# A change to a kernel

A Trainium2 kernel in Tile for eight cores. Each change is traced through the code before it is run; then its result is given, and at the end why.

## The inputs

From the reference program:

~~~python
kernel_name = 'mk_audio_tower_d1_tok_audfeat512_r4_ef332b'
~~~

The reference program's inputs, by name, type and shape, before any split over the cores:

~~~text
x: bfloat16 [8, 375, 23]
L0_tok_W: bfloat16 [128, 115]
L0_tok_b: bfloat16 [128]
L0_attn_ln_g: bfloat16 [128]
L0_attn_ln_b: bfloat16 [128]
L0_attn_w_qkv: bfloat16 [128, 1536]
L0_attn_w_out: bfloat16 [512, 128]
L0_attn_b_out: bfloat16 [128]
L0_attn_w_res: bfloat16 [8, 1, 33, 1]
L0_ffn_positions: bfloat16 [128, 128]
L0_ffn_scales: bfloat16 [128]
L0_ffn_value_weight: bfloat16 [128, 128, 128]
L0_ffn_out_W: bfloat16 [128, 128]
L0_ffn_out_b: bfloat16 [128]
~~~

## The kernel

This version passes the check below. Parts that the changes do not touch are left out, as marked.

~~~python
import ml_dtypes
import numpy as np
import concourse.bass as bass
from concourse import mybir
from concourse.kernels.custom_comms.operand import get_peer_info
from concourse.libnrt import ArmIdentity
F = mybir.dt.float32
B = mybir.dt.bfloat16
H = mybir.dt.float16
ACT = mybir.ActivationFunctionType
ALU = mybir.AluOpType
AX = mybir.AxisListType
PAD = 13
N = 384
NTOK = 2968.0
EPS = 1e-5
HALVES = (slice(0, 64), slice(64, 128))
def input_shard_spec():
    return {"x": (("core_a", "core_b", "hbm"), None, None)}
def kernel(tc, ins, outs):
    nc = tc.nc
    out = outs[0]
    GROUP = [list(range(8))]
    PA = {ArmIdentity(k, n=128).logical: ArmIdentity(k, n=128).pa for k in range(128)}
    v, s, g, pe, sp = nc.vector, nc.scalar, nc.gpsimd, nc.tensor, nc.sync
# ... lines 26 to 41 left out
    sdram = nc.inline_tensor(sn, name="stab")
    def mm(o, l, r, start=True, stop=True, **k):
        return pe.matmul(o, l, r, start=start, stop=stop, **k)
    def quad(o, l, r, pairs, start=True, stop=True):
        for j, p in enumerate(pairs):
            for sl in HALVES:
                mm(o[sl, j, :], l(sl, p), r(sl, p), start=start, stop=stop, skip_group_check=True)
    ENG = mybir.EngineType
    with (
        nc.allow_low_precision(reason="fp32 inside, rounded once on output"),
        tc.manual_schedule(engines={ENG.SP, ENG.PE, ENG.DVE, ENG.Activation, ENG.Pool}),
        tc.sbuf_pool(name="cst", bufs=1) as cp,
        tc.sbuf_pool(name="wk", bufs=3) as wp,
        tc.sbuf_pool(name="pk", bufs=4) as kp,
        tc.sbuf_pool(name="yk", bufs=6) as yp,
        tc.psum_pool(name="psa", bufs=3) as pa,
        tc.psum_pool(name="psb", bufs=3) as pb,
        tc.psum_pool(name="psc", bufs=1) as pc,
        tc.tile_pool(name="dr", bufs=1, space=bass.MemoryType.DRAM) as dp,
    ):
        cnt = [0]
        def T(shape, dt, name):
            return cp.tile(shape, dt, name=name)
        def ps(name, shape=(128, 512), dt=F, tag="w"):
            cnt[0] += 1
            pool = {"w": pa, "y": pb, "z": pc, "j": pc}[tag]
            return pool.tile(list(shape), dt, name=f"{name}_{cnt[0]}", tag=tag)
        s.preload_act_table_set("natural_log_exp_and_others")
        xw = T([128, 3, 115], B, "xw")
        xin = ins["x"]
        sp.dma_start(out=xw[PAD:128, 0, :], in_=bass.AP(xin, 0, [[23, 115], [1, 115]]))
        sp.dma_start(out=xw[:, 1:3, :], in_=bass.AP(xin, 115 * 23, [[23, 128], [128 * 23, 2], [1, 115]]))
        tokW = T([128, 115], B, "tokW")
        s.dma_start(out=tokW[:], in_=ins["L0_tok_W"][:])
        cols = T([128, 3], B, "cols")
        s.dma_start(out=cols[:, 0:1], in_=ins["L0_tok_b"][:].unsqueeze(1))
        wqkv = T([128, 1536], B, "wqkv")
        sp.dma_start(out=wqkv[:], in_=ins["L0_attn_w_qkv"][:])
        pos = T([128, 128], B, "pos")
        sp.dma_start(out=pos[:], in_=ins["L0_ffn_positions"][:])
        oW = T([128, 128], B, "oW")
        sp.dma_start(out=oW[:], in_=ins["L0_ffn_out_W"][:])
        sel2 = T([32, 3], F, "sel2")
        sp.dma_start(out=sel2[:], in_=sdram[:])
        ct = T([128, 258], B, "ct")
        sp.dma_start(out=ct[:], in_=cdram[:])
        colg = T([128, 2], B, "colg")
        sp.dma_start(out=colg[:, 0:1], in_=ins["L0_attn_ln_g"][:].unsqueeze(1))
        sp.dma_start(out=colg[:, 1:2], in_=ins["L0_attn_ln_b"][:].unsqueeze(1))
        wres = T([8, 33], B, "wres")
        sp.dma_start(out=wres[:], in_=ins["L0_attn_w_res"][:].rearrange("h a k b -> h (a k b)"))
# ... lines 93 to 96 left out
        ident = T([128, 128], B, "ident")
# ... lines 98 to 105 left out
        idf = T([128, 128], F, "idf")
# ... lines 107 to 110 left out
        for sl in HALVES:
# ... lines 112 to 120 left out
        epsc = T([128, 3], F, "epsc")
# ... lines 122 to 124 left out
        mone = T([128, 1], F, "mone")
# ... lines 126 to 128 left out
        V = T([128, 8, 16, 128], B, "V")
        gat = T([128, 3, 8, 128], B, "gat")
        blk = T([8, 8, 64], B, "blk")
        g.affine_select(
            blk[:], onesb[0:8, 0:64].unsqueeze(1).to_broadcast([8, 8, 64]), [[-1, 8], [0, 64]], ALU.is_equal, 0.0,
            base=0, channel_multiplier=1,
        )
        sel = T([128, 24, 16, 8], B, "sel")
        selv = sel[:].rearrange("p a i j -> p a (i j)")
        idx = ident[:].rearrange("p (j d) -> p d j", d=16)
        idn = ident[:].rearrange("p (i g) -> p g i", g=8)
        cen = T([128, 128], B, "cen")
        g.tensor_scalar(cen[:], ident[:], -1.0 / 128, None, ALU.add)
        for i in range(13):
            g.tensor_copy(sel[:, 0:16, i, :], idx)
        jk = [None]
        def warm(n):
            for _ in range(n):
                if jk[0] is None:
                    jk[0] = ps("junk", tag="j")
                mm(jk[0][:, 0:128], wsrc[:, 0:128], wsrc[:, 0:128], skip_group_check=True)
        warm(28)
        HF = 192
        pT = ps("pT", (128, 512), B)
        pe.transpose(pT[0:115, 0:128], xw[:, 0, :], ident[:])
        pe.transpose(pT[0:115, 384:512], tokW[:], ident[:])
        for t in (1, 2):
            pe.transpose(pT[0:115, t * 128 : (t + 1) * 128], xw[:, t, :], ident[:])
        wxT = T([115, 512], B, "wxT")
        v.tensor_copy(wxT[:], pT[0:115, :])
# ... lines 159 to 195 left out
        mm(psm[:], arow[:], sel2[:])
        mkq = T([128, 4, 2, 128], B, "mkq")
        mqk = T([128, 4, 2, 128], B, "mqk")
        pwm = []
        for a, b in ((4, 0), (0, 4)):
            for q, sl in enumerate(HALVES):
                pw = ps("pw", (128, 4, 128), tag="y") if len(pwm) < 3 else ps("pw", (128, 4, 128), tag="z")
                for p in range(4):
                    mm(pw[:, p, :], wT[sl, a + p, :], wT[sl, b + p, :])
                pwm.append(pw)
        bn = T([128, 5], F, "bn")
        v.tensor_copy(bn[:, 3:4], psm[:, 0:1])
        v.tensor_scalar(bn[:, 0:1], psm[:, 0:1], psm[:, 1:2], EPS, ALU.mult, ALU.add)
        s.activation(bn[:, 1:2], psm[:, 2:3], ACT.Ln, bias=bn[:, 0:1])
        s.activation(bn[:, 2:3], bn[:, 1:2], ACT.Exp, scale=-0.5)
        for dst, q, pw in ((mkq, 0, pwm[0]), (mkq, 1, pwm[1])):
            s.copy(dst[:, :, q, :], pw[:])
        warm(16)
        hn = T([128, N], H, "hn")
        pht = [ps("pht", (128, 128), H) for t in range(3)]
        for t in range(3):
            v.tensor_scalar(
                hn[:, t * 128 : (t + 1) * 128], hr[:, t * 128 : (t + 1) * 128], bn[:, 3:4], bn[:, 2:3],
                ALU.subtract, ALU.mult,
            )
            pe.transpose(pht[t][:], hn[:, t * 128 : (t + 1) * 128], idh[:])
        wout = T([128, 4, 128], B, "wout")
        g.tensor_copy(wout[0:1, 0, 0:1], arow[0:1, 0:1])
        gf = T([128, 3], F, "gf")
        g.tensor_copy(gf[:, 0:2], colg[:])
# ... lines 226 to 228 left out
        sp.dma_start(out=wout[:], in_=ins["L0_attn_w_out"][:].rearrange("(a p) c -> p a c", p=128))
        wzd = dp.tile([8, 287], B, name="wzd")
        toep = T([128, 8, 160], B, "toep")
        g.tensor_copy(wz[:, 127:160], wres[:, ::-1])
        sp.dma_start(out=wzd[:], in_=wz[:])
        wzt = wzd[:]
        rows = T([128, 3, 128], B, "rows")
        sp.dma_start(out=rows[:, 0, :], in_=ins["L0_attn_b_out"][:].partition_broadcast(128))
        sp.dma_start(out=rows[:, 1, :], in_=ins["L0_ffn_scales"][:].partition_broadcast(128))
        sp.dma_start(out=rows[:, 2, :], in_=ins["L0_ffn_out_b"][:].partition_broadcast(128))
        sp.dma_start(out=toep[:], in_=bass.AP(wzt.tensor, wzt.offset, [[1, 128], [287, 8], [1, 160]]))
# ... lines 240 to 247 left out
        def lns(t):
            v.bn_stats(st6[:, t, :], pht[t][:])
        def lna(t):
            v.bn_aggr(mv[:, t, :], st6[:, t, :])
            s.activation(lw[:, t : t + 1], mv[:, t, 1:2], ACT.Ln, bias=epsc[:, 1:2], scale=1.0 + EPS)
            s.activation(lw[:, 3 + t : 4 + t], lw[:, t : t + 1], ACT.Exp, scale=-0.5)
        def lnx(t):
            v.tensor_scalar(xn[:, t, :], pht[t][:], mv[:, t, 0:1], lw[:, 3 + t : 4 + t], ALU.subtract, ALU.mult)
        lns(0), lna(0), lns(1), lna(1), lnx(0), lns(2), lna(2), lnx(1), lnx(2)
        s.copy(mqk[:, :, 0, :], pwm[2][:])
        s.copy(mqk[:, :, 1, :], pwm[3][:])
        posT = T([128, 128], B, "posT")
        pos0 = T([128, 128], B, "pos0")
        posq = T([128, 128], B, "posq")
        posb = T([128, 128], F, "posb")
        oWT = T([128, 128], B, "oWT")
        pf_ = ps("pT3", (128, 256), B, tag="y")
        pe.transpose(pf_[:, 0:128], pos[:], ident[:])
        pe.transpose(pf_[:, 128:256], oW[:], ident[:])
        warm(20)
        pxl = ps("pxl", (128, 64), tag="z")
        for t in range(3):
            mm(pxl[:], xn[:, t, :], ct[:, t * 64 : (t + 1) * 64], start=t == 0, stop=t == 2)
        xl = T([128, 64], B, "xl")
        v.scalar_tensor_tensor(xl[:], pxl[:], gf[:, 2:3], cntb[:], ALU.mult, ALU.add)
        hs = T([128, 3, 128], F, "hs")
        for t in range(3):
            s.copy(hs[:, t, :], pht[t][:])
        s.activation(lw[:, 6:9], mv[:, :, 1], ACT.Ln, bias=epsc[:, 0:1])
        s.activation(lw[:, 9:12], lw[:, 6:9], ACT.Exp, scale=-0.5)
        s.copy(pos0[:], pf_[:, 0:128])
        s.copy(oWT[:], pf_[:, 128:256])
        hx = T([128, 3, 128], F, "hx")
        def hx_t(t):
            g.tensor_scalar(hx[:, t, :], hs[:, t, :], mv[:, t, 0:1], lw[:, 9 + t : 10 + t], ALU.subtract, ALU.mult)
        hx_t(0)
        pxT = ps("pxT", (128, N), B)
# ... lines 285 to 299 left out
        for q, sl in enumerate(HALVES):
# ... lines 301 to 318 left out
        U = T([128, 4, 128], H, "U")
# ... lines 320 to 323 left out
        a1 = T([128, 4, N], B, "a1")
        resT = T([128, 4, N], B, "resT")
        P_ = {}
        def tl(t):
            return slice(t * 128, (t + 1) * 128)
        def pv_mm(t):
            P_["v", t] = ps("pv", tag="j" if t == 1 else "w")
            mm(P_["v", t][:], xnR[:, tl(t)], wqkv[:, 1024:1536])
        def pv_ev(t):
            s.copy(vt[:, t, :], P_["v", t][:])
        def p3_mm(p):
            P_["3", p] = ps("p3", (128, N))
            mm(P_["3", p][:], hm[:, tl(p)], xnR[:])
        def p3_mx(p):
            v.tensor_reduce(m3[:, p : p + 1], P_["3", p][:], axis=AX.X, op=ALU.max, negate=True)
        def p3_ex(p):
            s.activation(
                e3r[:, p, :], P_["3", p][:], ACT.Exp, bias=m3[:, p : p + 1], accum_out=m3[:, 4 + p : 5 + p]
            )
        def e3_T(t):
            P_["e3", t] = ps("p3t", (128, 512), B)
            for p in range(4):
                pe.transpose(P_["e3", t][:, tl(p)], e3r[:, p, tl(t)], ident[:])
        def e3_ev(t, e):
            (s.copy if e else v.tensor_copy)(e3[:, t, :], P_["e3", t][:])
        def w3_mm(ps_):
            if "w3" not in P_:
                P_["w3"] = ps("pw3", (128, 4, 64))
            for p in ps_:
                for t in range(3):
                    for q, sl in enumerate(HALVES):
                        c0 = p * 128 + q * 64
                        mm(P_["w3"][sl, p, :], vt[:, t, c0 : c0 + 64], e3[:, t, c0 : c0 + 64], start=t == 0,
                           stop=t == 2, skip_group_check=True)
        def u_mm():
            P_["u"] = ps("pu0", (128, 4, 128))
            quad(P_["u"], lambda sl, p: w3[sl, p, :], lambda sl, p: wout[sl, p, :], range(4))
        def u_ev():
            v.tensor_tensor(U[:], P_["u"][:], r3[:].unsqueeze(2).to_broadcast([128, 4, 128]), op=ALU.mult)
        def p1_mm(t):
            P_["1", t] = ps("p1")
            mm(P_["1", t][:], xnT[:, tl(t)], gm[:], stop=False, skip_group_check=True)
        def p1_mx(t):
            v.tensor_reduce(
                m1[:, t, :], P_["1", t][:].rearrange("p (a b) -> p a b", a=8), axis=AX.X, op=ALU.max, negate=True
            )
        def p1_T(ts_):
            jk[0] = None
            P_["m"] = ps("pm", (8, 256), tag="j")
            for k, t in enumerate(ts_):
                mm(P_["m"][:, k * 128 : (k + 1) * 128], m1[:, t, :], ident[:])
        def p1_Te(ts_):
            v.tensor_copy(
                m1T[:, ts_[0] : ts_[-1] + 1, :].rearrange("p a b -> p (a b)"), P_["m"][:, 0 : len(ts_) * 128]
            )
        def p1_sub(t):
            mm(P_["1", t][:], m1T[:, t, :], blk[:].rearrange("p a b -> p (a b)"), start=False, skip_group_check=True)
        def e1_ex(t):
            s.activation(e1[:, t, :], P_["1", t][:], ACT.Exp)
            e1_sum(t)
        def e1_sum(t):
            src_ = e1[:, t, :].rearrange("p (a b) -> p a b", a=8)
            w_ = 32
            while w_:
                g.tensor_tensor(sq1[:, t, :, 0:w_], src_[:, :, 0:w_], src_[:, :, w_ : 2 * w_], op=ALU.add)
                src_ = sq1[:, t]
                w_ //= 2
        def e1_rec(t):
            e1v = e1[:, t, :].rearrange("p (a b) -> p a b", a=8)
            v.reciprocal(sq1[:, t, :, 1:2], sq1[:, t, :, 0:1])
            g.tensor_tensor(e1v, e1v, sq1[:, t, :, 1:2].to_broadcast([128, 8, 64]), op=ALU.mult)
        def a1_T(t):
            P_["a", t] = ps("pa1", (128, 4, 128), B)
            for p in range(4):
                pe.transpose(P_["a", t][:, p, :], e1[:, t, tl(p)], ident[:])
        def a1_ev(t):
            v.tensor_copy(a1[:, :, tl(t)], P_["a", t][:])
        def cv_mm(p):
            pr = P_["c", p] = ps("pr", (128, N), tag="j")
            for t in range(3):
                lo_c = max(0, t * 128 - 16)
                hi_c = min(N, t * 128 + 144)
                q0 = lo_c - (t * 128 - 16)
                for q, sl in enumerate(HALVES):
                    c0 = p * 128 + q * 64
                    mm(pr[sl, lo_c:hi_c], vt[:, t, c0 : c0 + 64], toep[:, 2 * p + q, q0 : q0 + hi_c - lo_c],
                       start=t == 0, stop=t == 2, skip_group_check=True)
        def cv_ev(p):
            s.copy(resT[:, p, :], P_["c", p][:])
        def ro_mm(t):
            P_["o", t] = ps("po", (128, 128))
            mm(P_["o", t][:], idf[:], hx[:, t, :], stop=False)
            for p in range(4):
                mm(P_["o", t][:], resT[:, p, tl(t)], wout[:, p, :], start=False, stop=False)
        def fw_q():
            P_["q"] = ps("pq", (128, 256), tag="j")
            mm(P_["q"][:, 0:128], cen[:], pos0[:])
            mm(P_["q"][:, 128:256], onesb[:], posq[:])
        def fw_qe():
            s.mul(posT[:], P_["q"][:, 0:128], -2.0)
            s.copy(posb[:], P_["q"][:, 128:256])
            g.memset(gat[:], 0.0)
        bg = {
            "0A": lambda: (p3_mm(0), p1_mm(2), p3_mx(0)),
            "0G": lambda: (p3_mm(1), fw_q()),
            "0B": lambda: (p3_ex(0), fw_qe(), p1_mx(2)),
            "1A": lambda: (p1_T((2,)), p1_Te((2,)), p3_mx(1)),
            "1G": lambda: (p3_mm(2), p1_sub(2)),
            "1B": lambda: (e1_ex(2), p3_ex(1), e1_rec(0), p3_mx(2)),
            "2A": lambda: (p3_mm(3),),
            "2G": lambda: (cv_mm(0),),
            "2B": lambda: (p3_ex(2), cv_ev(0), e1_rec(1), p3_mx(3)),
            "3A": lambda: (cv_mm(1),),
            "3G": lambda: (a1_T(0),),
            "3B": lambda: (p3_ex(3), cv_ev(1), a1_ev(0)),
            "4A": lambda: (cv_mm(2), a1_T(1), e1_rec(2), a1_ev(1)),
            "4G": lambda: (e3_T(0), e3_T(1)),
            "4B": lambda: (e3_ev(0, 1), cv_ev(2), e3_ev(1, 0)),
            "5A": lambda: (e3_T(2), cv_mm(3), e3_ev(2, 0)),
            "5G": lambda: (w3_mm(range(4)),),
            "5B": lambda: (s.copy(w3[:], P_["w3"][:]), cv_ev(3), v.reciprocal(r3[:], m3[:, 4:8])),
            "6A": lambda: (a1_T(2), u_mm(), a1_ev(2), u_ev()),
            "6G": lambda: (ro_mm(0), ro_mm(1), ro_mm(2)),
        }
        p1_mm(0)
        p1_mm(1)
        p1_mx(0)
        p1_mx(1)
        pv_mm(0)
        pv_mm(1)
        pv_ev(0)
        pv_ev(1)
        v.reciprocal(sm[:, 8:12], sm[:, 4:8])
        rcol = T([128, 4, 2], H, "rcol")
        v.tensor_tensor(
            rcol[:],
            ct[:, 256:258].unsqueeze(1).to_broadcast([128, 4, 2]),
            sm[:, 8:12].unsqueeze(2).to_broadcast([128, 4, 2]),
            op=ALU.mult,
# ... lines 463 to 475 left out
        paT = ps("paT", (128, 4, 64), H, tag="y")
# ... lines 477 to 479 left out
        g.tensor_tensor(hx[:], hx[:], rows[:, 0:1, :].to_broadcast([128, 3, 128]), op=ALU.add)
        aT = T([128, 4, 64], H, "aT")
        s.copy(aT[:], paT[:])
        p1_T((0, 1))
        pv_mm(2)
        p1_Te((0, 1))
        PR = ((0, 1), (2, 3))
        G16 = T([128, 4, 64], H, "G16")
        pG = []
        for q in range(2):
            pg_ = ps("pG", (128, 2, 64), tag="y")
            quad(pg_, lambda sl, p: aT[sl, p, :], lambda sl, p: aT[sl, p, :], PR[q])
            pG.append(pg_)
        v.tensor_copy(G16[:, 0:2, :], pG[0][:])
        s.copy(G16[:, 2:4, :], pG[1][:])
        p1_sub(0)
        p1_sub(1)
        s.activation(posq[:], pos0[:], ACT.Square)
        pv_ev(2)
        e1_ex(0)
        e1_ex(1)
        pGG = []
        for q in range(2):
            pg_ = ps("pGG", (128, 2, 64), tag="y")
            quad(pg_, lambda sl, p: G16[sl, p, :], lambda sl, p: G16[sl, p, :], PR[q])
            pGG.append(pg_)
        g.tensor_copy(V[0:1, 0:8, 0, 0:1], cmg[0:1, 0:8].unsqueeze(2))
        vsrc = ins["L0_ffn_value_weight"]
        for a in range(8):
            sp.dma_start(
                out=V[:, a].rearrange("p d e -> p (d e)"),
                in_=bass.AP(vsrc, a * 16384, [[131072, 16], [2048, 8], [1, 2048]]),
            )
        pcm = ps("pcm", (128, 16), tag="z")
        mm(pcm[:], onesf[:], cmg[:])
        cv = T([128, 4], F, "cv")
        v.tensor_reduce(cv[:, 0:1], pcm[:], axis=AX.X, op=ALU.max)
        v.reciprocal(cv[:, 1:2], cv[:, 0:1])
        R = []
        gt = T([128, 4, 64], F, "gt")
        v.tensor_scalar(gt[:], G16[:], cv[:, 1:2], -3.5, ALU.mult, ALU.mult)
        v.tensor_tensor(cv[:, 3:4], cv[:, 1:2], cv[:, 1:2], op=ALU.mult)
        Y = []
        for q in range(2):
            y = yp.tile([128, 2, 64], H, name="Y", tag=f"Y{q}")
            s.activation(y[:], G16[:, 2 * q : 2 * q + 2, :], ACT.Copy, scale=cv[:, 1:2])
            Y.append(y)
        for q in range(2):
            r_ = yp.tile([128, 2, 64], H, name="R", tag=f"R{q}")
            v.scalar_tensor_tensor(r_[:], pGG[q][:], cv[:, 3:4], gt[:, 2 * q : 2 * q + 2, :], ALU.mult, ALU.add)
            R.append(r_)
        Z = yp.tile([128, 4, 64], H, name="Z", tag="Z")
        s.activation(Z[:], an[:], ACT.Copy, scale=cv[:, 1:2])
        def zfin(R, S, Z):
            pz = ps("pzz2", (128, 4, 64), tag="z")
            for sl in HALVES:
                mm(pz[sl], i3p[sl, :], Z[sl], start=True, stop=False, skip_group_check=True)
            for sl in HALVES:
                mm(pz[sl], i275[sl, :], S[sl], start=False, stop=False, skip_group_check=True)
            quad(pz, lambda sl, p: R[p // 2][sl, p % 2, :], lambda sl, p: S[sl, p, :], range(4), start=False)
            Zn = yp.tile([128, 4, 64], H, name="Z", tag="Z")
            s.mul(Zn[:], pz[:], 0.25)
            return Zn
        S = Rp = None
        for it in range(6):
            if it:
# ... lines 546 to 550 left out
                for q in range(2):
                    r_ = yp.tile([128, 2, 64], H, name="R", tag=f"R{q}")
                    v.scalar_tensor_tensor(r_[:], Y[q][:], -3.5, pz[q][:], ALU.mult, ALU.add)
                    R.append(r_)
                Z = zfin(Rp, S, Z)
# ... lines 556 to 558 left out
            if it < 5:
# ... lines 560 to 565 left out
                for q in range(2):
# ... lines 567 to 569 left out
                    y = yp.tile([128, 2, 64], H, name="Y", tag=f"Y{q}")
# ... lines 571 to 575 left out
            S = yp.tile([128, 4, 64], H, name="S", tag="S")
            v.scalar_tensor_tensor(S[:], Z[:], 3.5, pzz[:], ALU.mult, ALU.subtract)
            bg[f"{it}B"]()
            Y = Yn
        bg["6A"]()
        Z = zfin(R, S, Z)
        bg["6G"]()
        P = T([128, 4, 128], B, "P")
        for q in range(2):
            pP = ps("pP", (128, 2, 128), tag="y")
            quad(pP, lambda sl, p: Z[sl, p, :], lambda sl, p: U[sl, p, :], PR[q])
            (s.copy if q else v.tensor_copy)(P[:, 2 * q : 2 * q + 2, :], pP[:])
        h2 = T([128, 3, 128], F, "h2")
        h2b = T([128, 3, 128], F, "h2b")
        mv2 = T([128, 3, 2], F, "mv2")
        st2 = T([128, 3, 6], F, "st2")
        f2 = T([128, 3, 8], F, "f2")
        xf = T([128, 3, 128], B, "xf")
        at = T([128, 3, 128], B, "at")
        XR = T([128, 3, 16, 128], B, "XR")
        AR = T([128, 3, 8, 128], B, "AR")
        xd = [dp.tile([128, 128], B, name=f"xd{t}") for t in range(3)]
        ad = [dp.tile([128, 128], B, name=f"ad{t}") for t in range(3)]
        h2h = T([128, 3, 128], B, "h2h")
        def head(t):
            sl = tl(t)
            po = P_["o", t][:]
            for p in range(4):
                mm(po, a1[:, p, sl], P[:, p, :], start=False, stop=p == 3)
            yield
            if t:
                s.copy(h2[:, t, :], po)
                s.copy(h2h[:, t, :], po)
                po = h2[:, t, :]
                yield
            else:
                v.tensor_copy(h2h[:, t, :], po)
            v.bn_stats(st2[:, t, :], po)
            v.bn_aggr(mv2[:, t, :], st2[:, t, :])
            pxf = ps("pxf", (128, 128), B, tag="y")
            pe.transpose(pxf[:], h2h[:, t, :], ident[:])
            g.tensor_scalar(f2[:, t, 7:8], mv2[:, t, 1:2], EPS, None, ALU.add)
            g.tensor_tensor(f2[:, t, 2:3], f2[:, t, 7:8], mone[:], op=ALU.pow)
            g.tensor_scalar(f2[:, t, 3:4], mv2[:, t, 1:2], f2[:, t, 2:3], 128.0, ALU.mult, ALU.mult)
            yield
            hT = wp.tile([128, 128], B, name="hT", tag="hT")
            v.tensor_copy(hT[:], pxf[:])
            pd = ps("pd", (128, 128), tag="z")
            mm(pd[:], hT[:], posT[:])
            s.activation(f2[:, t, 0:1], mv2[:, t, 1:2], ACT.Ln, bias=epsc[:, 0:1])
            s.activation(f2[:, t, 1:2], f2[:, t, 0:1], ACT.Exp, scale=-0.5)
            yield
            d2 = wp.tile([128, 128], F, name="d2", tag="d2")
            v.scalar_tensor_tensor(d2[:], pd[:], f2[:, t, 1:2], posb[:], ALU.mult, ALU.add)
            v.tensor_scalar(d2[:], d2[:], f2[:, t, 3:4], 1e-12, ALU.add, ALU.max)
            v.tensor_scalar(xf[:, t, :], po, mv2[:, t, 0:1], f2[:, t, 1:2], ALU.subtract, ALU.mult)
            if t:
                g.tensor_tensor(h2b[:, t, :], po, rows[:, 2, :], op=ALU.add)
            else:
                v.tensor_tensor(h2b[:, t, :], po, rows[:, 2, :], op=ALU.add)
            yield
            s.activation(d2[:], d2[:], ACT.Ln)
            s.activation(d2[:], d2[:], ACT.Exp, scale=0.5)
            s.activation(d2[:], d2[:], ACT.Ln, bias=epsc[:, 2:3])
            s.activation(d2[:], d2[:], ACT.Exp, scale=-1.0)
            pxr = []
            pxf = ps("pxf", (128, 128), B, tag="y")
            pe.transpose(pxf[:], xf[:, t, :], ident[:])
            xfT = wp.tile([128, 128], B, name="xfT", tag="xfT")
            if t == 0:
                v.tensor_copy(xfT[:], pxf[:])
                for q in range(4):
                    if q < 3:
                        pxr.append(ps("pxr", (128, 4, 128)))
                    else:
                        pxr.append(ps("pxr", (128, 4, 128), tag="y"))
                    for k in range(4):
                        mm(pxr[q][:, k, :], selv[:, q * 4 + k, :], xfT[:])
            yield
            v.tensor_tensor(d2[:], d2[:], rows[:, 1, :], op=ALU.mult)
            v.tensor_reduce(f2[:, t, 4:5], d2[:], axis=AX.X, op=ALU.max, negate=True)
            if t:
                s.copy(xfT[:], pxf[:])
                sp.dma_start(out=xd[t][:], in_=xfT[:])
                xdt = xd[t][:]
                sp.dma_start(
                    out=XR[:, t].rearrange("p d e -> p (d e)"),
                    in_=bass.AP(xdt.tensor, xdt.offset, [[0, 16], [2048, 8], [1, 2048]]),
                )
            else:
                s.copy(XR[:, t, 8:12, :], pxr[2][:])
            yield
            s.activation(at[:, t, :], d2[:], ACT.Exp, bias=f2[:, t, 4:5], accum_out=f2[:, t, 5:6])
            if t == 0:
                v.tensor_copy(XR[:, t, 0:4, :], pxr[0][:])
                v.tensor_copy(XR[:, t, 4:8, :], pxr[1][:])
            yield
            pat = ps("pat", (128, 128), B, tag="z" if t else "w")
            pe.transpose(pat[:], at[:, t, :], ident[:])
            atT = wp.tile([128, 128], B, name="atT", tag="atT")
            (s.copy if t else v.tensor_copy)(atT[:], pat[:])
            if t:
                sp.dma_start(out=ad[t][:], in_=atT[:])
                adt = ad[t][:]
                sp.dma_start(
                    out=AR[:, t].rearrange("p d e -> p (d e)"),
                    in_=bass.AP(adt.tensor, adt.offset, [[1024, 16], [0, 8], [1, 1024]]),
                )
            else:
                par = [ps("par", (128, w_, 128), tag=g_) for w_, g_ in ((1, "y"), (4, "w"), (3, "w"))]
                for k in range(8):
                    q = (k + 3) // 4
                    mm(par[q][:, (k + 3) % 4 if q else 0, :], selv[:, 16 + k, :], atT[:])
                s.copy(XR[:, t, 12:16, :], pxr[3][:])
                v.tensor_copy(AR[:, t, 0:1, :], par[0][:])
                s.copy(AR[:, t, 1:5, :], par[1][:])
                s.copy(AR[:, t, 5:8, :], par[2][:])
            v.reciprocal(f2[:, t, 6:7], f2[:, t, 5:6])
        C0 = (12, 0, 0)
        def prod(t, ng):
            c = C0[t]
            pr_ = kp.tile([128, 16, 128], B, name="prod", tag="prod")
            P_["pr", t, ng] = pr_
            cuts = (0, 5, 13) if t == 0 and ng == 0 else (0, 13)
            for a, b in zip(cuts, cuts[1:]):
                v.tensor_tensor(
                    pr_[:, a:b, c:], XR[:, t, a:b, c:], AR[:, t, ng : ng + 1, c:].to_broadcast([128, b - a, 128 - c]),
                    op=ALU.mult,
                )
            g.tensor_tensor(
                pr_[:, 13:16, c:], XR[:, t, 13:16, c:], AR[:, t, ng : ng + 1, c:].to_broadcast([128, 3, 128 - c]),
                op=ALU.mult,
            )
        def mats(t, ng):
            c = C0[t]
            if ng == 0:
                P_["pf", t] = ps("pf", (128, 128), tag="y")
            for dg in range(16):
                mm(P_["pf", t][:, c:], V[:, ng, dg, :], P_["pr", t, ng][:, dg, c:], start=ng == 0 and dg == 0,
                   stop=ng == 7 and dg == 15)
        def fin1(t):
            c = C0[t]
            fT = P_["fT", t] = wp.tile([128, 128], B, name="fT", tag="fT")
            if c:
                g.memset(fT[:, 0:c], 0.0)
            s.copy(fT[:, c:], P_["pf", t][:, c:])
        def fin2(t):
            py = ps("py", (128, 128), tag="y")
            mm(py[:], P_["fT", t][:], oWT[:])
            v.scalar_tensor_tensor(gat[:, t, 0], py[:], f2[:, t, 6:7], h2b[:, t, :], ALU.mult, ALU.add)
        OUTS = ((0, 115), (115, 243), (243, 371))
        with tc.collective(replica_groups=GROUP, shared_outs=[gat[:]], sems=3) as cc:
            first_send = [True]
            def send(t):
                for arm in tc.SwitchCoreId([mybir.EngineType.Pool], n=128):
                    r = arm.logical % 8
                    root = arm.logical - r
                    if r:
                        info = get_peer_info(arm.pa, PA[root])
                        cc.remote_dma(
                            gat[:, t, r],
                            gat[:, t, 0],
                            remote_sem=cc.sems[t],
                            pid=info.peer_pid,
                            routing_id=info.peer_routing_id,
                            dma_engine_mask=info.peer_dma_mask,
                        )
                    else:
                        if first_send[0]:
                            cc.wait_entry_barrier(synchronizes=[])
                        n_in = sum(
                            bin(get_peer_info(PA[root + q], arm.pa).peer_dma_mask).count("1") for q in range(1, 8)
                        )
                        cc.wait_inc(cc.sems[t], n_in, acquire=[gat[:, t]])
                first_send[0] = False
                a, b = OUTS[t]
                sp.dma_start(
                    out=out[:, a:b, :].rearrange("r t c -> t r c"), in_=gat[PAD if t == 0 else 0 : 128, t]
                )
            hd = [head(t) for t in range(3)]
            def adv(t, n=1):
                for _ in range(n):
                    next(hd[t], None)
            adv(0, 2)
            adv(1)
            adv(2)
            adv(0)
            adv(1)
            adv(2)
            warm(6)
            adv(0)
            adv(0)
            adv(1)
            warm(4)
            adv(0)
            warm(4)
            adv(0)
            warm(8)
            adv(0)
            seq = [(t, ng) for t in range(3) for ng in range(8)]
            AHEAD = 3
            for i in range(len(seq) + AHEAD):
                if i < len(seq):
                    prod(*seq[i])
                if i >= AHEAD:
                    t, ng = seq[i - AHEAD]
                    mats(t, ng)
                    if t and ng == 0:
                        fin1(t - 1)
                    if t and ng == 1:
                        fin2(t - 1)
                        send(t - 1)
                adv(1)
                adv(2)
            fin1(2)
            fin2(2)
            send(2)
~~~

## The check

Each version is built for the chip and then run in the instruction-level simulator with its race detector on. The run must end, and the outputs must be finite and agree with the reference within bounds. A version can fail by a data race, a semaphore race, a deadlock, NaN or inf, wrong values, a read of memory that it has not written, or a refusal by the build. The simulator fills memory that was never written with NaN and refuses most reads of bytes that still belong to an earlier tile. Tile gives a tile its slot at its first write; tiles of one tag take their slots in the order in which the code first writes them, while other ready work may be reordered; a deadlock over slots is found when the kernel is built.

## Change 1, to the kernel above

~~~diff
--- before.py
+++ after.py
@@ -208,7 +208,7 @@
         v.tensor_scalar(bn[:, 0:1], psm[:, 0:1], psm[:, 1:2], EPS, ALU.mult, ALU.add)
         s.activation(bn[:, 1:2], psm[:, 2:3], ACT.Ln, bias=bn[:, 0:1])
         s.activation(bn[:, 2:3], bn[:, 1:2], ACT.Exp, scale=-0.5)
-        for dst, q, pw in ((mkq, 0, pwm[0]), (mkq, 1, pwm[1])):
+        for dst, q, pw in ((mkq, 0, pwm[0]), (mkq, 1, pwm[1]), (mqk, 1, pwm[3])):
             s.copy(dst[:, :, q, :], pw[:])
         warm(16)
         hn = T([128, N], H, "hn")
@@ -255,7 +255,6 @@
             v.tensor_scalar(xn[:, t, :], pht[t][:], mv[:, t, 0:1], lw[:, 3 + t : 4 + t], ALU.subtract, ALU.mult)
         lns(0), lna(0), lns(1), lna(1), lnx(0), lns(2), lna(2), lnx(1), lnx(2)
         s.copy(mqk[:, :, 0, :], pwm[2][:])
-        s.copy(mqk[:, :, 1, :], pwm[3][:])
         posT = T([128, 128], B, "posT")
         pos0 = T([128, 128], B, "pos0")
         posq = T([128, 128], B, "posq")
@@ -264,7 +263,7 @@
         pf_ = ps("pT3", (128, 256), B, tag="y")
         pe.transpose(pf_[:, 0:128], pos[:], ident[:])
         pe.transpose(pf_[:, 128:256], oW[:], ident[:])
-        warm(20)
+        warm(34)
         pxl = ps("pxl", (128, 64), tag="z")
         for t in range(3):
             mm(pxl[:], xn[:, t, :], ct[:, t * 64 : (t + 1) * 64], start=t == 0, stop=t == 2)
@@ -411,10 +410,19 @@
         def cv_ev(p):
             s.copy(resT[:, p, :], P_["c", p][:])
         def ro_mm(t):
-            P_["o", t] = ps("po", (128, 128))
-            mm(P_["o", t][:], idf[:], hx[:, t, :], stop=False)
-            for p in range(4):
-                mm(P_["o", t][:], resT[:, p, tl(t)], wout[:, p, :], start=False, stop=False)
+            n = 2 if t else 1
+            P_["o", t] = ps("po", (128, n, 128))
+            mm(P_["o", t][:], idf[:], hx[:, t : t + n, :], stop=False, skip_group_check=True)
+            for k in range(n):
+                for p in range(4):
+                    mm(P_["o", t][:, k, :], resT[:, p, tl(t + k)], wout[:, p, :], start=False, stop=False,
+                       skip_group_check=True)
+        def po_mm(t):
+            n = 2 if t else 1
+            for k in range(n):
+                for p in range(4):
+                    mm(P_["o", t][:, k, :], a1[:, p, tl(t + k)], P[:, p, :], start=False, stop=p == 3,
+                       skip_group_check=True)
         def fw_q():
             P_["q"] = ps("pq", (128, 256), tag="j")
             mm(P_["q"][:, 0:128], cen[:], pos0[:])
@@ -424,13 +432,13 @@
             s.copy(posb[:], P_["q"][:, 128:256])
             g.memset(gat[:], 0.0)
         bg = {
-            "0A": lambda: (p3_mm(0), p1_mm(2), p3_mx(0)),
-            "0G": lambda: (p3_mm(1), fw_q()),
-            "0B": lambda: (p3_ex(0), fw_qe(), p1_mx(2)),
-            "1A": lambda: (p1_T((2,)), p1_Te((2,)), p3_mx(1)),
-            "1G": lambda: (p3_mm(2), p1_sub(2)),
+            "0A": lambda: (p3_mm(0), warm(4), p3_mx(0)),
+            "0G": lambda: (p1_mm(2), warm(2)),
+            "0B": lambda: (e1_ex(1), p3_ex(0), p1_mx(2)),
+            "1A": lambda: (p3_mm(1), p1_T((2,)), p1_Te((2,)), p3_mx(1)),
+            "1G": lambda: (p3_mm(2), p1_sub(2), warm(2)),
             "1B": lambda: (e1_ex(2), p3_ex(1), e1_rec(0), p3_mx(2)),
-            "2A": lambda: (p3_mm(3),),
+            "2A": lambda: (p3_mm(3), warm(2), s.activation(posq[:], pos0[:], ACT.Square)),
             "2G": lambda: (cv_mm(0),),
             "2B": lambda: (p3_ex(2), cv_ev(0), e1_rec(1), p3_mx(3)),
             "3A": lambda: (cv_mm(1),),
@@ -443,7 +451,7 @@
             "5G": lambda: (w3_mm(range(4)),),
             "5B": lambda: (s.copy(w3[:], P_["w3"][:]), cv_ev(3), v.reciprocal(r3[:], m3[:, 4:8])),
             "6A": lambda: (a1_T(2), u_mm(), a1_ev(2), u_ev()),
-            "6G": lambda: (ro_mm(0), ro_mm(1), ro_mm(2)),
+            "6G": lambda: (fw_q(), fw_qe(), ro_mm(0)),
         }
         p1_mm(0)
         p1_mm(1)
@@ -492,12 +500,9 @@
             pG.append(pg_)
         v.tensor_copy(G16[:, 0:2, :], pG[0][:])
         s.copy(G16[:, 2:4, :], pG[1][:])
+        pv_ev(2)
+        warm(2)
         p1_sub(0)
-        p1_sub(1)
-        s.activation(posq[:], pos0[:], ACT.Square)
-        pv_ev(2)
-        e1_ex(0)
-        e1_ex(1)
         pGG = []
         for q in range(2):
             pg_ = ps("pGG", (128, 2, 64), tag="y")
@@ -512,6 +517,8 @@
             )
         pcm = ps("pcm", (128, 16), tag="z")
         mm(pcm[:], onesf[:], cmg[:])
+        p1_sub(1)
+        warm(8)
         cv = T([128, 4], F, "cv")
         v.tensor_reduce(cv[:, 0:1], pcm[:], axis=AX.X, op=ALU.max)
         v.reciprocal(cv[:, 1:2], cv[:, 0:1])
@@ -530,6 +537,7 @@
             R.append(r_)
         Z = yp.tile([128, 4, 64], H, name="Z", tag="Z")
         s.activation(Z[:], an[:], ACT.Copy, scale=cv[:, 1:2])
+        e1_ex(0)
         def zfin(R, S, Z):
             pz = ps("pzz2", (128, 4, 64), tag="z")
             for sl in HALVES:
@@ -597,100 +605,155 @@
         xd = [dp.tile([128, 128], B, name=f"xd{t}") for t in range(3)]
         ad = [dp.tile([128, 128], B, name=f"ad{t}") for t in range(3)]
         h2h = T([128, 3, 128], B, "h2h")
-        def head(t):
-            sl = tl(t)
-            po = P_["o", t][:]
-            for p in range(4):
-                mm(po, a1[:, p, sl], P[:, p, :], start=False, stop=p == 3)
-            yield
-            if t:
-                s.copy(h2[:, t, :], po)
-                s.copy(h2h[:, t, :], po)
-                po = h2[:, t, :]
-                yield
-            else:
-                v.tensor_copy(h2h[:, t, :], po)
-            v.bn_stats(st2[:, t, :], po)
-            v.bn_aggr(mv2[:, t, :], st2[:, t, :])
+        def rep_a(t, atT, tags, evs):
+            cuts = (0, 1, 5, 8) if len(tags) == 3 else (0, 4, 8)
+            for q, (a, b) in enumerate(zip(cuts, cuts[1:])):
+                par = ps("par", (128, b - a, 128), tag=tags[q])
+                for k in range(a, b):
+                    mm(par[:, k - a, :], selv[:, 16 + k, :], atT)
+                evs.append((AR[:, t, a:b, :], par))
+        hT = T([128, 3, 128], B, "hT")
+        xfT = T([128, 3, 128], B, "xfT")
+        atT = T([128, 3, 128], B, "atT")
+        dd = T([128, 3, 128], F, "dd")
+        def head0():
+            po_mm(0)
+            ro_mm(1)
+            po = P_["o", 0][:, 0, :]
+            v.tensor_copy(h2h[:, 0, :], po)
+            v.bn_stats(st2[:, 0, :], po)
+            v.bn_aggr(mv2[:, 0, :], st2[:, 0, :])
             pxf = ps("pxf", (128, 128), B, tag="y")
-            pe.transpose(pxf[:], h2h[:, t, :], ident[:])
-            g.tensor_scalar(f2[:, t, 7:8], mv2[:, t, 1:2], EPS, None, ALU.add)
-            g.tensor_tensor(f2[:, t, 2:3], f2[:, t, 7:8], mone[:], op=ALU.pow)
-            g.tensor_scalar(f2[:, t, 3:4], mv2[:, t, 1:2], f2[:, t, 2:3], 128.0, ALU.mult, ALU.mult)
-            yield
-            hT = wp.tile([128, 128], B, name="hT", tag="hT")
-            v.tensor_copy(hT[:], pxf[:])
+            pe.transpose(pxf[:], h2h[:, 0, :], ident[:])
+            po_mm(1)
+            v.tensor_copy(hT[:, 0, :], pxf[:])
             pd = ps("pd", (128, 128), tag="z")
-            mm(pd[:], hT[:], posT[:])
-            s.activation(f2[:, t, 0:1], mv2[:, t, 1:2], ACT.Ln, bias=epsc[:, 0:1])
-            s.activation(f2[:, t, 1:2], f2[:, t, 0:1], ACT.Exp, scale=-0.5)
-            yield
-            d2 = wp.tile([128, 128], F, name="d2", tag="d2")
-            v.scalar_tensor_tensor(d2[:], pd[:], f2[:, t, 1:2], posb[:], ALU.mult, ALU.add)
-            v.tensor_scalar(d2[:], d2[:], f2[:, t, 3:4], 1e-12, ALU.add, ALU.max)
-            v.tensor_scalar(xf[:, t, :], po, mv2[:, t, 0:1], f2[:, t, 1:2], ALU.subtract, ALU.mult)
-            if t:
-                g.tensor_tensor(h2b[:, t, :], po, rows[:, 2, :], op=ALU.add)
-            else:
-                v.tensor_tensor(h2b[:, t, :], po, rows[:, 2, :], op=ALU.add)
-            yield
-            s.activation(d2[:], d2[:], ACT.Ln)
-            s.activation(d2[:], d2[:], ACT.Exp, scale=0.5)
-            s.activation(d2[:], d2[:], ACT.Ln, bias=epsc[:, 2:3])
-            s.activation(d2[:], d2[:], ACT.Exp, scale=-1.0)
+            mm(pd[:], hT[:, 0, :], posT[:])
+            s.activation(f2[:, 0, 0:1], mv2[:, 0, 1:2], ACT.Ln, bias=epsc[:, 0:1])
+            s.activation(f2[:, 0, 1:2], f2[:, 0, 0:1], ACT.Exp, scale=-0.5)
+            v.tensor_scalar(f2[:, 0, 7:8], mv2[:, 0, 1:2], EPS, None, ALU.add)
+            v.reciprocal(f2[:, 0, 2:3], f2[:, 0, 7:8])
+            v.tensor_scalar(f2[:, 0, 3:4], f2[:, 0, 2:3], mv2[:, 0, 1:2], 128.0, ALU.mult, ALU.mult)
+            b_h2()
+            warm(8)
+            v.scalar_tensor_tensor(dd[:, 0, :], pd[:], f2[:, 0, 1:2], posb[:], ALU.mult, ALU.add)
+            v.tensor_scalar(dd[:, 0, :], dd[:, 0, :], f2[:, 0, 3:4], 1e-12, ALU.add, ALU.max)
+            v.tensor_scalar(xf[:, 0, :], po, mv2[:, 0, 0:1], f2[:, 0, 1:2], ALU.subtract, ALU.mult)
+            b_T()
+            pxf = ps("pxf", (128, 128), B, tag="y")
+            pe.transpose(pxf[:], xf[:, 0, :], ident[:])
+            s.activation(dd[:, 0, :], dd[:, 0, :], ACT.Ln)
+            s.activation(dd[:, 0, :], dd[:, 0, :], ACT.Exp, scale=0.5)
+            v.tensor_copy(xfT[:, 0, :], pxf[:])
+            v.tensor_tensor(h2b[:, 0, :], po, rows[:, 2, :], op=ALU.add)
+            s.activation(dd[:, 0, :], dd[:, 0, :], ACT.Ln, bias=epsc[:, 2:3])
+            s.activation(dd[:, 0, :], dd[:, 0, :], ACT.Exp, scale=-1.0)
+            b_bn()
             pxr = []
-            pxf = ps("pxf", (128, 128), B, tag="y")
-            pe.transpose(pxf[:], xf[:, t, :], ident[:])
-            xfT = wp.tile([128, 128], B, name="xfT", tag="xfT")
-            if t == 0:
-                v.tensor_copy(xfT[:], pxf[:])
-                for q in range(4):
-                    if q < 3:
-                        pxr.append(ps("pxr", (128, 4, 128)))
-                    else:
-                        pxr.append(ps("pxr", (128, 4, 128), tag="y"))
-                    for k in range(4):
-                        mm(pxr[q][:, k, :], selv[:, q * 4 + k, :], xfT[:])
-            yield
-            v.tensor_tensor(d2[:], d2[:], rows[:, 1, :], op=ALU.mult)
-            v.tensor_reduce(f2[:, t, 4:5], d2[:], axis=AX.X, op=ALU.max, negate=True)
-            if t:
-                s.copy(xfT[:], pxf[:])
-                sp.dma_start(out=xd[t][:], in_=xfT[:])
+            for q in range(4):
+                pxr.append(ps("pxr", (128, 4, 128), tag="y" if q == 3 else "w"))
+                for k in range(4):
+                    mm(pxr[q][:, k, :], selv[:, q * 4 + k, :], xfT[:, 0, :])
+            v.tensor_tensor(dd[:, 0, :], dd[:, 0, :], rows[:, 1, :], op=ALU.mult)
+            v.tensor_reduce(f2[:, 0, 4:5], dd[:, 0, :], axis=AX.X, op=ALU.max, negate=True)
+            b_hT()
+            s.activation(at[:, 0, :], dd[:, 0, :], ACT.Exp, bias=f2[:, 0, 4:5], accum_out=f2[:, 0, 5:6])
+            v.tensor_copy(XR[:, 0, 0:4, :], pxr[0][:])
+            v.tensor_copy(XR[:, 0, 4:8, :], pxr[1][:])
+            s.copy(XR[:, 0, 8:12, :], pxr[2][:])
+            b_pd()
+            warm(1)
+            pat = ps("pat", (128, 128), B)
+            pe.transpose(pat[:], at[:, 0, :], ident[:])
+            v.tensor_copy(atT[:, 0, :], pat[:])
+            s.copy(XR[:, 0, 12:16, :], pxr[3][:])
+            evs = []
+            rep_a(0, atT[:, 0, :], ("y", "w", "w"), evs)
+            v.tensor_copy(evs[0][0], evs[0][1][:])
+            for o_, i_ in evs[1:]:
+                s.copy(o_, i_[:])
+        def b_h2():
+            s.copy(h2[:, 1:3, :], P_["o", 1][:])
+            s.copy(h2h[:, 1:3, :], P_["o", 1][:])
+        def b_T():
+            P_["hT"] = ps("phT", (128, 2, 128), B, tag="y")
+            for k in range(2):
+                pe.transpose(P_["hT"][:, k, :], h2h[:, 1 + k, :], ident[:])
+        def b_bn():
+            for t in (1, 2):
+                v.bn_stats(st2[:, t, :], h2[:, t, :])
+            for t in (1, 2):
+                v.bn_aggr(mv2[:, t, :], st2[:, t, :])
+            g.tensor_scalar(f2[:, 1:3, 7:8], mv2[:, 1:3, 1:2], EPS, None, ALU.add)
+            g.tensor_tensor(f2[:, 1:3, 2:3], f2[:, 1:3, 7:8], mone[:].unsqueeze(1).to_broadcast([128, 2, 1]), op=ALU.pow)
+            g.tensor_tensor(f2[:, 1:3, 3:4], f2[:, 1:3, 2:3], mv2[:, 1:3, 1:2], op=ALU.mult)
+            g.tensor_scalar(f2[:, 1:3, 3:4], f2[:, 1:3, 3:4], 128.0, None, ALU.mult)
+        def b_hT():
+            s.copy(hT[:, 1:3, :], P_["hT"][:])
+            s.activation(f2[:, 1:3, 0:1], mv2[:, 1:3, 1:2], ACT.Ln, bias=epsc[:, 0:1])
+            s.activation(f2[:, 1:3, 1:2], f2[:, 1:3, 0:1], ACT.Exp, scale=-0.5)
+            g.tensor_tensor(f2[:, 1:3, 6:7], f2[:, 1:3, 1:2], mv2[:, 1:3, 0:1], op=ALU.mult)
+            g.tensor_scalar(f2[:, 1:3, 6:7], f2[:, 1:3, 6:7], -1.0, None, ALU.mult)
+            g.tensor_tensor(
+                h2b[:, 1:3, :], h2[:, 1:3, :], rows[:, 2:3, :].to_broadcast([128, 2, 128]), op=ALU.add
+            )
+        def b_pd():
+            P_["pd"] = ps("pd", (128, 2, 128), tag="z")
+            for k in range(2):
+                mm(P_["pd"][:, k, :], hT[:, 1 + k, :], posT[:])
+        def b_xf():
+            for t in (1, 2):
+                s.activation(xf[:, t, :], h2[:, t, :], ACT.Identity, bias=f2[:, t, 6:7], scale=f2[:, t, 1:2])
+        def b_xT():
+            P_["xT"] = ps("pxT", (128, 2, 128), B)
+            for k in range(2):
+                pe.transpose(P_["xT"][:, k, :], xf[:, 1 + k, :], ident[:])
+        def b_xe():
+            s.copy(xfT[:, 1:3, :], P_["xT"][:])
+            for t in (1, 2):
+                sp.dma_start(out=xd[t][:], in_=xfT[:, t, :])
                 xdt = xd[t][:]
                 sp.dma_start(
                     out=XR[:, t].rearrange("p d e -> p (d e)"),
                     in_=bass.AP(xdt.tensor, xdt.offset, [[0, 16], [2048, 8], [1, 2048]]),
                 )
-            else:
-                s.copy(XR[:, t, 8:12, :], pxr[2][:])
-            yield
-            s.activation(at[:, t, :], d2[:], ACT.Exp, bias=f2[:, t, 4:5], accum_out=f2[:, t, 5:6])
-            if t == 0:
-                v.tensor_copy(XR[:, t, 0:4, :], pxr[0][:])
-                v.tensor_copy(XR[:, t, 4:8, :], pxr[1][:])
-            yield
-            pat = ps("pat", (128, 128), B, tag="z" if t else "w")
-            pe.transpose(pat[:], at[:, t, :], ident[:])
-            atT = wp.tile([128, 128], B, name="atT", tag="atT")
-            (s.copy if t else v.tensor_copy)(atT[:], pat[:])
-            if t:
-                sp.dma_start(out=ad[t][:], in_=atT[:])
-                adt = ad[t][:]
-                sp.dma_start(
-                    out=AR[:, t].rearrange("p d e -> p (d e)"),
-                    in_=bass.AP(adt.tensor, adt.offset, [[1024, 16], [0, 8], [1, 1024]]),
+        def b_d2():
+            for t in (1, 2):
+                v.scalar_tensor_tensor(
+                    dd[:, t, :], P_["pd"][:, t - 1, :], f2[:, t, 1:2], posb[:], ALU.mult, ALU.add
                 )
-            else:
-                par = [ps("par", (128, w_, 128), tag=g_) for w_, g_ in ((1, "y"), (4, "w"), (3, "w"))]
-                for k in range(8):
-                    q = (k + 3) // 4
-                    mm(par[q][:, (k + 3) % 4 if q else 0, :], selv[:, 16 + k, :], atT[:])
-                s.copy(XR[:, t, 12:16, :], pxr[3][:])
-                v.tensor_copy(AR[:, t, 0:1, :], par[0][:])
-                s.copy(AR[:, t, 1:5, :], par[1][:])
-                s.copy(AR[:, t, 5:8, :], par[2][:])
-            v.reciprocal(f2[:, t, 6:7], f2[:, t, 5:6])
+            for t in (1, 2):
+                v.tensor_scalar(dd[:, t, :], dd[:, t, :], f2[:, t, 3:4], 1e-12, ALU.add, ALU.max)
+        def b_ln():
+            d_ = dd[:, 1:3, :]
+            s.activation(d_, d_, ACT.Ln)
+            s.activation(d_, d_, ACT.Exp, scale=0.5)
+            s.activation(d_, d_, ACT.Ln, bias=epsc[:, 2:3])
+            s.activation(d_, d_, ACT.Exp, scale=-1.0)
+        def b_mx():
+            d_ = dd[:, 1:3, :]
+            v.tensor_tensor(d_, d_, rows[:, 1:2, :].to_broadcast([128, 2, 128]), op=ALU.mult)
+            v.tensor_reduce(f2[:, 1:3, 4:5], d_, axis=AX.X, op=ALU.max, negate=True)
+            for t in (1, 2):
+                s.activation(at[:, t, :], dd[:, t, :], ACT.Exp, bias=f2[:, t, 4:5], accum_out=f2[:, t, 5:6])
+        def b_aT():
+            P_["aT"] = ps("paT", (128, 2, 128), B, tag="z")
+            for k in range(2):
+                pe.transpose(P_["aT"][:, k, :], at[:, 1 + k, :], ident[:])
+            s.copy(atT[:, 1:3, :], P_["aT"][:])
+            sp.dma_start(out=ad[2][:], in_=atT[:, 2, :])
+            adt = ad[2][:]
+            sp.dma_start(
+                out=AR[:, 2].rearrange("p d e -> p (d e)"),
+                in_=bass.AP(adt.tensor, adt.offset, [[1024, 16], [0, 8], [1, 1024]]),
+            )
+        def b_ar():
+            evs = []
+            rep_a(1, atT[:, 1, :], ("w", "w"), evs)
+            for o_, i_ in evs:
+                s.copy(o_, i_[:])
+        def b_rz():
+            v.reciprocal(f2[:, :, 6:7], f2[:, :, 5:6])
         C0 = (12, 0, 0)
         def prod(t, ng):
             c = C0[t]
@@ -752,41 +815,26 @@
                 sp.dma_start(
                     out=out[:, a:b, :].rearrange("r t c -> t r c"), in_=gat[PAD if t == 0 else 0 : 128, t]
                 )
-            hd = [head(t) for t in range(3)]
-            def adv(t, n=1):
-                for _ in range(n):
-                    next(hd[t], None)
-            adv(0, 2)
-            adv(1)
-            adv(2)
-            adv(0)
-            adv(1)
-            adv(2)
-            warm(6)
-            adv(0)
-            adv(0)
-            adv(1)
-            warm(4)
-            adv(0)
-            warm(4)
-            adv(0)
-            warm(8)
-            adv(0)
+            head0()
+            dv = {1: (b_d2, b_ln), 4: (b_mx,), 6: (b_rz,)}
+            pl = {0: (b_xf, b_xT, b_xe), 5: (b_aT,), 6: (b_ar,)}
             seq = [(t, ng) for t in range(3) for ng in range(8)]
             AHEAD = 3
             for i in range(len(seq) + AHEAD):
                 if i < len(seq):
                     prod(*seq[i])
+                    for f in dv.get(i, ()):
+                        f()
                 if i >= AHEAD:
                     t, ng = seq[i - AHEAD]
                     mats(t, ng)
+                    for f in pl.get(i - AHEAD, ()):
+                        f()
                     if t and ng == 0:
                         fin1(t - 1)
                     if t and ng == 1:
                         fin2(t - 1)
                         send(t - 1)
-                adv(1)
-                adv(2)
             fin1(2)
             fin2(2)
             send(2)
~~~

### Trace

1. Hunks in order.
 - `mqk[:, :, 1, :]` is copied from `pwm[3]` (tag z) earlier, and the later copy goes.
 - `warm(20)` becomes `warm(34)` (tag j).
 - `ro_mm` takes a width n, so `P_["o",1]` is [128,2,128] F, 1 KiB, tag w. `po_mm` is new.
 - The `bg` table: `p1_mm(2)` and `p3_mm(1)` move, `warm` calls enter 0A, 0G, 1G and 2A, `fw_q`/`fw_qe` move to 6G, Square moves to 2A.
 - `p1_sub` and `e1_ex` are respread, with `warm(2)` and `warm(8)` before the loop.
 - `head` generators become `head0` plus the `b_*` functions. Token blocks 1 and 2 are batched, and `AR[:, 1]` now comes from matmuls instead of DRAM.
 - The tail drives them through `dv` and `pl`.

2. `mqk` copy. `pwm` has four entries: three tag y and the fourth tag z. The loop reads `pwm[3]` after its four matmuls and writes mqk half 1, and `pwm[2]` is still copied later. The z slot frees sooner, before `pxl`. The first writer of `mqk` half 1 is this copy. Closed.

3. Tag w through the start (3 slots).
 - `p1_mm(0)`, `p1_mm(1)` and `pv_mm(0)` take three. `pv_mm(2)` takes pv0's slot after `pv_ev(0)`.
 - 0A `p3_mm(0)` needs pv2 freed, and `pv_ev(2)` now stands before the loop.
 - 0G `p1_mm(2)` needs p1_0 freed; `e1_ex(0)` reads it after `Z`, before the loop.
 - 1A `p3_mm(1)` needs p1_1 freed; `e1_ex(1)` is in 0B.
 - 1G `p3_mm(2)` reuses p3_0 after `p3_ex(0)` of 0B.
 - 2A `p3_mm(3)` reuses p1_2 or p3_1, both read in 1B.
 Every release is earlier in the code than the claim, so tag w holds here.

4. Data order of the respread parts. `e1_rec(0)` in 1B follows `e1_ex(0)`; `e1_rec(1)` in 2B follows `e1_ex(1)`. `p1_mx(2)` in 0B follows `p1_mm(2)` in 0G and precedes `p1_T((2,))` in 1A. `posq` is written in 2A and read by `fw_q` in 6G, and `pos0` is written long before. `posT` and `posb` are written in 6G and read in `head0`. `gat` memset in 6G is ahead of any `fin2`. These close.

5. Tag j has one slot: `tc.psum_pool(name="psc", bufs=1)`, with `"j": pc`. Question: which tile does each `warm` write? `warm` allocates only under `if jk[0] is None`, and the printed code resets it only in `p1_T` (`jk[0] = None`).
 - `p1_T((0, 1))`: reset, pm takes j; `p1_Te` reads it.
 - `warm(2)` before `p1_sub(0)`: None, so a new junk tile J1 is written after pm is free. `warm(8)`, 0A `warm(4)` and 0G `warm(2)` all write J1.
 - 1A `p1_T((2,))`: reset, a second pm; J1 has no later access, so it can be released. `p1_Te((2,))` reads pm.
 - 1G `warm(2)`: None, so junk J2 takes j. 2A `warm(2)` writes J2.
 - 2G `cv_mm(0)`: `ps("pr", (128, N), tag="j")` asks for the single j slot.

6. Does J2 have an access after `cv_mm(0)`? From 2G on, the printed code has `cv_mm(0..3)`, then `fw_q` in 6G, all tag j, and none of them sets `jk[0]`. `head0` then runs `warm(8)` after `b_h2()` and `warm(1)` after `b_pd()`. `jk[0]` still names J2, so `mm(jk[0][:, 0:128], ...)` writes J2 again. Before the change no `warm` ran between `p1_T((2,))` and the tail `warm(6)`; `jk[0]` was None there and a fresh tile followed the last `fw_q`/`cv_mm` user.

7. Consequence. A tile's release depends on all its accessors, so J2 gives up its slot only after the last matmul of `warm(1)` in `head0`. `cv_mm(0)`'s first matmul needs that slot. Both are on the tensor engine, and `manual_schedule` lists PE, so the chain is forced. `head0`'s `warm(8)` matmuls come later on the same queue, behind `cv_mm(0)`. The slot waits on a later PE instruction, which stands behind the waiting one: a cycle. It does not depend on timing.

8. Could left-out lines break it? Lines 546-550, 556-558, 560-565, 567-569 and 571-575 lie in the iteration loop and are not shown. A reset of `jk[0]` there would be required after 2A; the earlier version had no use for one in the loop, since its 1A reset already left None. The verdict rests on the printed lines.

9. Remaining places, `ro_mm`. `hx[:, 1:3, :]` gives 256 fp32 columns with start on the whole tile; the later matmuls have start=False and accumulate on set bits. One bank, one start. Group 0 is in another bank. Closed.

10. Head slots in w. `po` 0's last read is the `h2b` add, `po` 1's the `b_h2` copies; both precede the three w `pxr` tiles. `pat` follows the copies of `pxr[0]`, and the w `par` tiles follow the pxr copies. In y, `pxf`, `phT` and `pxf` give three, and the fourth, `pxr[3]`, reuses the first `pxf`, read by the `hT` copy. `par` y then uses the second `pxf`'s slot. `phT` is released by `b_hT`. No cycle.

11. `f2[:, 1:3, 6:7]` is used twice: as -mean·rstd by `b_xf` at i=3, then as the reciprocal by `b_rz` at i=6. The rewrite comes after the read and before `fin2(0)`, and column 5 is written at i=4 by `b_mx`. `b_d2` reads `P_["pd"]` and f2 column 3 before i=3, both written in `head0`. `AR[:, 1]` is written by `b_ar` at i=9, but `prod(1,0)` is at i=8 in `seq`. `pl` is indexed by i-AHEAD=6, so i=9.

12. That last point matters on its own: `prod(1, 0)` is issued at i=8 and reads `AR[:, 1, 0:1]`, while `rep_a(1, ...)` is traced at i=9. The read would find bytes not yet written by any traced instruction, a read of unwritten SBUF. It is a second fault, met only when something runs.

13. Weighing. Step 7's slot cycle is found when the kernel is built, before the simulator could meet step 12's unwritten `AR`. Both are certain from the printed lines, and the first to be met is the j-slot deadlock. Forecast: the build stops on a deadlock at `cv_mm(0)`, waiting for the junk tile that `head0` still writes.

Verdict before the run: it deadlocks (chance of passing: 4 in 100).

### Result

The version deadlocked.

~~~text
concourse.bass_interp.DeadlockException: Deadlock detected!
Tile pr_59_834 (needed by I-835, InstMatmult from kernel.py::44) is waiting for a slot of tag 'j' of pool 'psc' (bufs=1); all of that tag's slots are held by junk_51_753.
If the tiles on a line above must be live at the same time, raise bufs= for their tag or give some of them another tag.
Core 0, ins I-836, InstMatmult from kernel.py::44 deadlocked waiting for instruction I-835, InstMatmult from kernel.py::44 to start in instruction I-836
Core 0, ins I-837, InstMatmult from kernel.py::44 deadlocked waiting for instruction I-836, InstMatmult from kernel.py::44 to start in instruction I-837
~~~

## Trying a fix

Steps 5 to 7 found it: junk_51_753 is J2, held for head0's warm calls, and pr_59_834 is cv_mm(0)'s tile. cv_mm must drop jk[0], as p1_T does. Step 12's late AR[:, 1] write also needs b_aT and b_ar traced before i=8.

~~~diff
--- before.py
+++ after.py
@@ -399,4 +399,5 @@
             v.tensor_copy(a1[:, :, tl(t)], P_["a", t][:])
         def cv_mm(p):
+            jk[0] = None
             pr = P_["c", p] = ps("pr", (128, N), tag="j")
             for t in range(3):
@@ -818,5 +819,5 @@
             head0()
             dv = {1: (b_d2, b_ln), 4: (b_mx,), 6: (b_rz,)}
-            pl = {0: (b_xf, b_xT, b_xe), 5: (b_aT,), 6: (b_ar,)}
+            pl = {0: (b_xf, b_xT, b_xe), 3: (b_aT,), 4: (b_ar,)}
             seq = [(t, ng) for t in range(3) for ng in range(8)]
             AHEAD = 3
~~~

J2 now ends with 2A's warm, and head0's warm(8) claims a new tile after fw_qe. At i=6 b_aT follows b_mx of i=4, and z is free since b_d2 at i=1; b_ar at i=7 precedes prod(1, 0), and its two w tiles find slots already read. No space is added. What remains is the wide po accumulation and the batched arithmetic, which look sound but have not yet run, so a pass is likely. Chance of passing: 85 in 100.

The patched version passed the check.

The pass shows that the build no longer stops and that no read of unwritten `AR` remains; the patched version was not run on a chip. The patch cures both faults. Nothing of the change is taken back, but the `AR[:, 1]` chain now stands two trips earlier among the products. The two edits were run only together. Resetting `jk[0]` in `ps` for each tag `j` tile would also cover `fw_q` and `pv_mm(1)`.

## Why change 1 failed

The rule comes from the code and the message: with `bufs=1`, a tile must have its last access before the next tile of the tag is first written, when both are on an engine that `manual_schedule` lists. The kernel before the change kept to it as far as printed: after `p1_T((2,))` its next printed `warm` is the tail's `warm(6)`, later than every `cv_mm` and `fw_q`.

For the second fault, read from the code, the rule is that a read finds only what was written earlier in program order, so `AR[:, 1]` must be written before `prod(1, 0)`.

On a chip. The build stops while the instructions are being ordered, so no program exists and nothing reaches a chip.

The trace in hindsight. Steps 5 to 7 decided it: the junk tile of `"1G"`, `cv_mm(0)` on the single slot, and `head0` writing the old tile again.

Step 8 rested on left-out lines in the iteration loop; the deadlock shows that no reset there broke the cycle.

Step 12's second fault stands in the code, but no run met it: the build stopped first, and the patched version already had `b_ar` at i=7, ahead of `prod(1, 0)` at i=8.

To carry over. When a change adds uses of a cached scratch tile between other tiles of a tag with `bufs=1`, check that the cached name is dropped before its first use after another such tile. A later access through the old name, fixed behind the waiting tile by an order such as that of `manual_schedule`, keeps the slot held past the tile that waits for it.
